# A change to a kernel

A Trainium2 kernel in raw Bass. Each change is traced through the code before it is run; then its result is given, and at the end why.

## The inputs

The reference program's inputs, by name, type and shape:

~~~text
L0_attn_u: float32 [1, 2048, 256]
L0_attn_W_in: float32 [1160, 256]
L0_attn_conv_w: float32 [640, 4]
L0_attn_conv_b: float32 [640]
L0_attn_dt_bias: float32 [8]
L0_attn_A_log: float32 [8]
L0_attn_D_param: float32 [8]
L0_attn_norm_w: float32 [512]
L0_attn_W_out: float32 [256, 512]
L0_ffn_W_q: float32 [256, 128]
L0_ffn_keys: float32 [2, 64, 64]
L0_ffn_down_embed: float32 [512, 256]
L0_ffn_up_embed: float32 [512, 256]
L0_ffn_gate_w: float32 [256, 1024]
L0_ffn_up_w: float32 [256, 1024]
L0_ffn_down_w: float32 [1024, 256]
~~~

## The kernel

This version passes the check below. Parts that the changes do not touch are left out, as marked.

~~~python
import concourse.bass as bass
from concourse import mybir
from contextlib import ExitStack
SEQ, DM, P = 2048, 256, 128
TILES = SEQ // P
GT = 4
BLOCKS = TILES // GT
BT = GT * P
AG = 2
GROUPS = TILES // AG
AT = AG * P
KD = DM // P
INTER = 1024
FC = INTER // P
NKEY, TOPK, NEXP = 64, 8, 512
EC = NEXP // P
XKEYS = NEXP // NKEY
DI, NH, HD, NS, TAPS = 512, 8, 64, 64, 4
CC = DI // P
XBC = DI + 2 * NS
CONVC = XBC // P
CORDER = (CONVC - 1, *range(CONVC - 1))
LN_EPS = 1e-5
# ... lines 24 to 27 left out
def program(nc, A):
    fp32, bf16, f32r = mybir.dt.float32, mybir.dt.bfloat16, mybir.dt.float32r
    i32, u32 = mybir.dt.int32, mybir.dt.uint32
    HI, LO = 0, 1
    ALU, ACT, AX = mybir.AluOpType, mybir.ActivationFunctionType, mybir.AxisListType
    ds = bass.ds
    ctx = ExitStack()
    with ctx:
        def sb(name, shape, dt=fp32):
# ... lines 37 to 43 stand in the diff
        def part(layer, *shape, split=False):
            pool = "workr" if split else "work"
            n = 1
            for d in shape:
                n *= d
            at = used.get((layer, pool), 0)
            used[layer, pool] = at + n
            assert at + n <= WORK[pool], (layer, pool, at + n)
            v = (workr if split else work)[:, at:at + n]
            names = "abcd"[:len(shape)]
            if len(shape) == 1:
                return v
            return v.rearrange(f"p ({' '.join(names)}) -> p {' '.join(names)}", **dict(zip(names, shape)))
        x = sb("x", [P, TILES, DM])
        wq = sb("wq", [P, 2, KD, P], f32r)
        wg = sb("wg", [P, 2, KD, INTER], f32r)
        wu = sb("wu", [P, 2, KD, INTER], f32r)
        wd = sb("wd", [P, 2, FC, DM], f32r)
        de = sb("de", [P, 2, KD, NEXP], f32r)
        ue = sb("ue", [P, 2, EC, DM], f32r)
        keys = sb("keys", [P, P])
        win = part("att", 2, KD, XBC, split=True)
        wz = part("att", 2, KD, DI, split=True)
        wdt = part("att", 2, KD, NH, split=True)
        wo = sb("wo", [P, CC, DM])
        small = sb("small", [P, 49])
        convw = small[:, 0:20].rearrange("p (c k) -> p c k", k=TAPS)
        convb = small[:, 20:25]
        normw = small[:, 25:29]
        dtb, alog, dcol = small[:, 29:37], small[:, 37:45], small[:, 45:49]
        cst = sb("cst", [P, 4, P])
        ident, tri_incl, tri_after, ones = cst[:, 0, :], cst[:, 1, :], cst[:, 2, :], cst[:, 3, :]
        after_hi = sb("after_hi", [P, P], f32r)
        NSEL = NKEY + XKEYS + 1
        sel = sb("sel", [NSEL, EC + 1, P], f32r)
        selb = sb("selb", [NKEY + XKEYS, EC, P], bf16)
        iota = sb("iota", [P, NKEY])
        iotab = sb("iotab", [P, NKEY], bf16)
        negA = sb("negA", [P, NH])
        xn = part("ffn", 2, GT, DM)
        qT = part("ffn", SEQ)
# ... lines 85 to 93 stand in the diff
        rT = part("ffn", BT)
        rtok = part("ffn", GT, P)
        sxy = sb("sxy", [P, 2, GT, TOPK])
        ixy = sb("ixy", [P, 2, GT, TOPK], u32)
        ixyf = sb("ixyf", [P, 2, GT, TOPK])
# ... lines 99 to 129 left out
        xn_a = part("att", AG, DM)
# ... lines 131 to 153 left out
        stage, at = {}, after_norm
# ... lines 155 to 160 left out
        at = WORK["work"] - KD * (DI + NH)
# ... lines 162 to 166 left out
        bank = [ctx.enter_context(nc.psum_tensor(f"bank{n}", [P, 512], fp32)) for n in range(8)]
        in_x = [sem(f"in_x{n}") for n in range(BLOCKS)]
        in_w = {n: sem(f"in_{n}") for n in stage}
        x_there = sem("x_there")
        in_c, in_k, in_o = sem("in_consts"), sem("in_keys"), sem("in_wo")
        w_hi = sem("weights_hi")
        w_lo = {"v": sem("weights_lo_dve"), "p": sem("weights_lo_pool")}
        prep = sem("constants_prepared")
# ... lines 175 to 177 left out
        FFN_SEMS = {
# ... lines 179 to 182 left out
        ATT_SEMS = {
# ... lines 184 to 187 left out
        ffn_s = [{n: sem(f"f{L}_{n}") for names in FFN_SEMS.values() for n in names} for L in range(2)]
        att_s = {n: sem(f"a_{n}") for names in ATT_SEMS.values() for n in names}
# ... lines 190 to 195 left out
        def nth(n):
            return n + CREDIT
        class Chain:
            def __init__(self, eng, s):
                self.eng, self.s, self.before, self.base, self.n = eng, s, 0, 0, 0
            def do(self, ins):
                ins.then_inc(self.s, 1)
                self.n += 1
                return self.n
            def wait(self, n=None):
                self.eng.wait_ge(self.s, self.base + (self.n if n is None else n))
# ... lines 207 to 218 left out
        SPLITS = [("wq", wq, "v"), ("wu", wu, "p"), ("wg", wg, "v"), ("wd", wd, "p"), ("de", de, "v"), ("ue", ue, "p")]
        SPLITS_A = [("win", win, "v"), ("wz", wz, "v"), ("wdt", wdt, "v")]
        UNITS = [("F", n) for n in range(7)] + [("E", 0), ("F", 7), ("E", 1), ("E", 2), ("E", 3)]
        NU = len(UNITS)
# ... lines 223 to 225 left out
        NORDER = (0, 2, 1, 3)
# ... lines 227 to 230 left out
        def full(t):
            return t[tuple(slice(None) for _ in t.shape)]
# ... lines 233 to 238 left out
        def split_lo(eng, unit, who, weights, done):
            for n, (name, t, by) in enumerate(weights):
                if by == who:
                    eng.wait_ge(w_hi, done + n + 1)
                    unit.tensor_tensor(flat(t, LO), stage[name], flat(t, HI).bitcast(fp32), ALU.subtract).then_inc(w_lo[by], 1)
        def wait_split(eng, weights):
            for by, s in w_lo.items():
# ... lines 246 to 268 stand in the diff
            sync.wait_ge(out_sent, 16 * BLOCKS)
        @block.vector
        def _(dve):
            ch = Chain(dve, dve_done)
# ... lines 273 to 276 left out
            def rsqrt(step, var, y, scale):
                vh, w, t, bits = (rs[:, n, 0:var.shape[1]] for n in range(4))
                if step == 0:
                    ch.do(v.tensor_scalar(vh, var, -0.5, None, ALU.mult))
                    return ch.do(v.tensor_scalar(bits.bitcast(i32), var.bitcast(i32), 1, None, ALU.logical_shift_right))
                if step == 1:
                    return ch.do(v.tensor_scalar(w.bitcast(i32), bits.bitcast(i32), -1.0, RSQRT_MAGIC, ALU.mult, ALU.add))
                if step == RSQRT - 1:
                    return ch.do(v.tensor_scalar(y, w, scale, None, ALU.mult))
                if step % 3 == 2:
                    return ch.do(v.tensor_tensor(t, w, w, ALU.mult))
                if step % 3 == 0:
# ... lines 289 to 309 stand in the diff
                                    mv[:, ds(t + g, 1), 0:1].rearrange("p a b -> p (a b)"), rstd[:, ds(t + g, 1)],
                                    ALU.subtract, ALU.mult).then_inc(done, 1)
            def sums_of(t, tiles, done):
                dve.wait_ge(done, nth(t + tiles))
                alone()
                for g in range(tiles):
                    ch.do(v.bn_stats(stats[:, t + g, :], x[:, t + g, :]))
            def sq8(t):
                return t.rearrange("p g (a b) -> p g a b", b=TOPK)
            def routing(i, S, part):
# ... lines 320 to 327 left out
                elif part == 1:
                    ch.wait()
# ... lines 330 to 335 left out
                    v.tensor_tensor(dxy[:, :, :], sxyv[:, :, :], sxyv[:, :, 0:1].to_broadcast([P, 2 * GT, TOPK]),
                                    ALU.subtract).then_inc(S["dxy"], 1)
                elif part == 2:
                    ch.wait()
# ... lines 340 to 343 left out
                    ch.wait()
# ... lines 345 to 347 left out
                elif part == 3:
                    ch.wait()
# ... lines 350 to 352 left out
                    ch.wait()
# ... lines 354 to 370 left out
                elif part == 5:
# ... lines 372 to 384 left out
                    ch.wait()
                    v.tensor_tensor(TT[:, :, NKEY:NKEY + XKEYS], rx[:, :, 0:XKEYS],
                                    zlog[:, :].unsqueeze(2).to_broadcast([P, GT, XKEYS]), ALU.subtract).then_inc(S["tt"], 1)
                else:
# ... lines 389 to 394 left out
                    ch.wait()
# ... lines 396 to 407 left out
            def experts(i, S, c):
# ... lines 409 to 413 left out
                if c == EC - 1:
                    dve.wait_ge(S["ge"], nth(i * (EC + 1) + EC))
                    dve.wait_ge(S["rbps"], nth(i + 1))
                    v.tensor_tensor(E[:, c % 2, :], E[:, c % 2, :], bank[6][:, :], ALU.add).then_inc(S["ge"], 1)
                dve.wait_ge(S["tp"], nth(k))
                v.scalar_tensor_tensor(TP[:, c % 2, :], TP[:, c % 2, :], 1.0, bank[pair("E", c)][:, :], ALU.add, ALU.mult)\
                    .then_inc(S["sp"], 1)
            def query_lo(i, S):
                dve.wait_ge(S["tts"], nth(i + 1))
                v.tensor_tensor(TTs[:, LO, :], bank[6][0:NSEL, :], TTs[:, HI, :].bitcast(fp32), ALU.subtract).then_inc(S["ttl"], 1)
            def step(u, i, S):
                kind, n, j = unit(u, i)
                (hidden if kind == "F" else experts)(j, S, n)
            PARTS = {6: (0,), 7: (1,), 8: (2,), 9: (3,), 10: (4,), 11: (6,), 12: (5,), 13: (7,), 14: (8,), 15: (9,)}
            PARTS0 = {0: (2,), 1: (3,), 2: (4, 6), 3: (5, 7), 4: (8,), 5: (9,)}
# ... lines 429 to 434 stand in the diff
                        for part in PARTS.get(u, ()):
                            routing(i + 1, S, part)
                        if u == QUERIES:
                            query_lo(i + 1, S)
                if not more:
                    finished(i, S, L)
            def finished(i, S, L):
                for g in range(GT):
                    t = i * GT + g
                    if g == 0:
                        dve.wait_ge(S["ecol"], nth(i * EC + EC))
                    v.scalar_tensor_tensor(x[:, t, :], bank[4 + g // 2][:, DM * (g % 2):DM * (g % 2 + 1)], 0.25, x[:, t, :],
# ... lines 447 to 452 stand in the diff
                ch.do(v.tensor_scalar(small[:, 0:25], small[:, 0:25], 0.5, None, ALU.mult))
                for c in range(CC):
                    ch.do(v.tensor_scalar(diagD[:, c, :], ident, dcol[:, c:c + 1], None, ALU.mult))
                v.tensor_copy(after_hi[:, :], tri_after).then_inc(prep, 1)
                v.memset(hist[:, :, :], 0.0).then_inc(prep, 1)
                v.memset(state[:, :], 0.0).then_inc(prep, 1)
                dve.wait_ge(in_w["sel"], 16)
                selw = stage["sel"].rearrange("p (c q) -> p c q", q=P)
                v.tensor_copy(selb[:, :, :], selw[0:NSEL - 1, 0:EC, :]).then_inc(prep, 1)
                v.tensor_copy(sel[:, :, :], selw).then_inc(prep, 1)
                dve.wait_ge(prep, 5)
                ch.wait()
# ... lines 465 to 493 stand in the diff
                    ch.leave(BLOCKS - 1)
# ... lines 495 to 509 stand in the diff
                if step == 0:
                    dve.wait_ge(S["eu"], nth(f + 2))
                    return ch.do(v.tensor_scalar(s1, u1, 2.0, None, ALU.add))
                if step == 1:
                    return ch.do(v.reciprocal(s1, s1))
                if step == 2:
                    return ch.do(v.tensor_tensor(s1, s1, u1, ALU.mult))
                if step == 3:
                    return ch.do(v.tensor_tensor(s2, s1, s1, ALU.mult))
                if step == 4:
                    return ch.do(v.tensor_scalar(pl, s2, 1.0 / (2 * SERIES + 1), None, ALU.mult))
                if step < 4 + SERIES:
                    return ch.do(v.scalar_tensor_tensor(pl, pl, 1.0 / (2 * (4 + SERIES - step) + 1), s2, ALU.add, ALU.mult))
                if step == 4 + SERIES:
                    return ch.do(v.scalar_tensor_tensor(pl, pl, 1.0, s1, ALU.add, ALU.mult))
                if step == 5 + SERIES:
                    return ch.do(v.tensor_scalar(raw, raw, 0.0, None, ALU.max))
                return ch.do(v.scalar_tensor_tensor(dt[:, q, :, :].rearrange("p g h -> p (g h)"), pl, 2.0, raw, ALU.mult, ALU.add))
            def conv(f, q, p, between=None):
                c = CORDER[p]
                dst = xB[:, :] if c == CC else xc[:, q, c, :]
                dve.wait_ge(S["u"], nth(f * CONVC + (p + 1)))
                for k in range(TAPS - 2, -1, -1):
                    if k < TAPS - 2:
                        ch.wait(last)
                    w = v.scalar_tensor_tensor(dst, U[:, p % 2, k:k + AT], convw[:, c, k:k + 1], dst, ALU.mult, ALU.add)
                    if k:
                        last = ch.do(w)
                    else:
                        w.then_inc(S["conv"], 1)
                    if between:
                        between()
            def conv_silu(f, q, p):
                c = CORDER[p]
                dve.wait_ge(S["tc"], nth(f * CONVC + (p + 1)))
                if c < CC:
                    v.scalar_tensor_tensor(xc[:, q, c, :], TC[:, p % 2, :], 1.0, xc[:, q, c, :], ALU.add, ALU.mult).then_inc(S["xc"], 1)
                    return
                ch.do(v.scalar_tensor_tensor(BTt[:, q, :], TC[0:NS, p % 2, :], 1.0, xB[0:NS, :], ALU.add, ALU.mult))
                v.scalar_tensor_tensor(CTt[:, q, :], TC[NS:P, p % 2, :], 1.0, xB[NS:P, :], ALU.add, ALU.mult).then_inc(S["xc"], 1)
            class Steps:
                def __init__(self, step, count, *args):
                    self.step, self.count, self.args, self.n, self.last = step, count, args, 0, None
                def __call__(self):
                    if self.n < self.count:
                        if self.last is not None:
                            ch.wait(self.last)
                        self.last = self.step(self.n, *self.args)
                        self.n += 1
            def lo_of(f, q):
                dve.wait_ge(S["h"], nth(f + 1))
                v.tensor_tensor(hTb[:, q, LO, :], bank[0][:, :], hTb[:, q, HI, :].bitcast(fp32), ALU.subtract).then_inc(S["hl"], 1)
# ... lines 562 to 617 left out
            def group(b, q, front, prev):
# ... lines 619 to 622 left out
                sizes = Steps(softplus, SOFTPLUS if front else 0, f, r)
                def chains():
                    for _ in range(2):
                        sizes()
                        norm()
                if front:
                    dve.wait_ge(S["hps"], nth(f))
# ... lines 630 to 651 left out
                if prev:
                    ch.wait(norm.last)
# ... lines 654 to 656 left out
                if front:
                    conv(f, r, 1, chains)
                    while sizes.n < sizes.count:
                        sizes()
                    ch.wait(sizes.last)
# ... lines 662 to 664 left out
                    conv(f, r, 2)
# ... lines 666 to 669 left out
            def rest_of_front(f, q):
                conv_silu(f, q, 1)
                for p in (3, 4):
                    conv(f, q, p)
                    conv_silu(f, q, p - 1)
# ... lines 675 to 687 stand in the diff
            step_sizes(0, 0)
            step_sizes_lo(0, 0)
            conv(0, 0, 2)
            rest_of_front(0, 0)
            scan_in(1)
            group(0, 0, True, False)
            with dve.Fori(0, GROUPS // 2 - 1) as j:
                ch.enter(j, 2 * (FRONT + PREV))
                group(j * 2 + 1, 1, True, True)
# ... lines 697 to 702 stand in the diff
                norm()
            ch.wait()
            residual(GROUPS - 1)
            dve.wait_ge(S["x1"], nth(TILES))
            ffn(1)
        @block.scalar
        def _(act):
# ... lines 710 to 716 left out
            def hidden_hi(i, S, f):
# ... lines 718 to 720 left out
                s.activation(gus[:, HI, f % 2, :], gu[:, f % 2, :], ACT.Copy).then_inc(S["guh"], 1)
            def experts(i, S, c):
# ... lines 723 to 726 left out
                act.wait_ge(S["pps"], nth(k))
                s.activation(TP[:, c % 2, :], bank[pair("E", c)][:, :], ACT.Tanh, scale=0.5).then_inc(S["tp"], 1)
            def experts_hi(i, S, c):
# ... lines 730 to 732 left out
                s.activation(coefs[:, HI, c % 2, :], coef[:, c % 2, :], ACT.Copy).then_inc(S["coh"], 1)
            def scores(i, S, part):
                if part == 0:
                    act.wait_ge(S["rps"], nth(i + 1))
                    act.wait_ge(S["rtps"], nth(i))
                    s.activation(rT[:, :], bank[6][:, :], ACT.Copy).then_inc(S["rT"], 1)
                elif part == 1:
                    act.wait_ge(S["rtps"], nth(i + 1))
                    act.wait_ge(S["tt"], nth(i))
                    s.activation(rtok[:, :, :].rearrange("p g k -> p (g k)"), bank[7][:, :], ACT.Copy).then_inc(S["rtok"], 1)
                elif part == 2:
                    act.wait_ge(S["dxy"], nth(i + 1))
                    s.activation(exy[:, :, :], dxy[:, :, :], ACT.Exp).then_inc(S["exy"], 1)
                elif part == 3:
                    act.wait_ge(S["zs"], nth(i + 1))
                    s.activation(zlog[:, :], zsum[:, :], ACT.Ln).then_inc(S["zlog"], 1)
                else:
                    act.wait_ge(S["ttps"], nth(i + 1))
                    act.wait_ge(S["rbps"], nth(i))
                    s.activation(TTs[:, HI, :], bank[6][0:NSEL, :], ACT.Copy).then_inc(S["tts"], 1)
                    act.wait_ge(S["ddps"], nth(i + 1))
                    act.wait_ge(S["dps"], nth(i * EC))
                    s.activation(DDs[:, :], bank[7][0:NSEL - 1, :], ACT.Copy).then_inc(S["dds"], 1)
            SCORES = {6: (1,), 8: (2,), 11: (3,), QUERIES: (4,)}
            SCORES0 = {0: (2,), 3: (3,), 5: (4,)}
            def step(u, i, S):
                kind, n, j = unit(u, i)
                before = unit(u - 1, i) if u else None
                if before and before[0] == "F":
                    hidden_hi(before[2], S, before[1])
# ... lines 763 to 773 stand in the diff
                if not more:
# ... lines 775 to 808 stand in the diff
                    s.activation(flat(t, HI), stage[name], ACT.Copy).then_inc(w_hi, 1)
# ... lines 810 to 817 stand in the diff
                s.activation(hTb[:, q, HI, :], bank[0][:, :], ACT.Copy).then_inc(S["h"], 1)
            def conv_in(f, q, p):
                c = CORDER[p]
                act.wait_ge(S["conv"], nth(f * CONVC + (p - 1)))
                s.activation(U[:, p % 2, 0:TAPS - 1], hist[:, c, :], ACT.Copy).then_inc(S["hist"], 1)
                act.wait_ge(S["pps"], nth(f * CONVC + (p + 1)))
                s.activation(U[:, p % 2, TAPS - 1:], bank[p % 2][:, 0:AT], ACT.Copy).then_inc(S["hist"], 1)
                act.wait_ge(S["ydps"], nth((f - 1) * AG))
                s.activation(xB[:, :] if c == CC else xc[:, q, c, :], bank[p % 2][:, 0:AT], ACT.Identity,
                             bias=convb[:, c:c + 1], scale=convw[:, c, TAPS - 1:TAPS]).then_inc(S["hist"], 1)
                act.wait_ge(S["hist"], nth(f * (3 * CONVC) + (3 * p + 1)))
                s.activation(hist[:, c, :], bank[p % 2][:, AT - TAPS + 1:AT], ACT.Copy).then_inc(S["u"], 1)
            def conv_tanh(f, q, p):
                c = CORDER[p]
                act.wait_ge(S["conv"], nth(f * CONVC + (p + 1)))
                act.wait_ge(S["xc"], nth(f * CONVC + (p - 1)))
                s.activation(TC[:, p % 2, :], xB[:, :] if c == CC else xc[:, q, c, :], ACT.Tanh).then_inc(S["tc"], 1)
# ... lines 835 to 844 left out
            def tokens(k):
                act.wait_ge(S["xps"], nth(k))
                act.wait_ge(S["xdt"], nth(k - 1))
                s.activation(xtok[:, :], bank[2][:, :], ACT.Copy).then_inc(S["xt"], 1)
                act.wait_ge(S["cbm"], nth(k))
                act.wait_ge(S["stps"], nth(k - 1))
                s.activation(Btok[:, :], bank[7][:, P:P + NS], ACT.Copy).then_inc(S["bt"], 1)
            def gated_t(k):
                act.wait_ge(S["ytps"], nth(k))
                act.wait_ge(S["ss"], nth(k))
                s.activation(ygT[:, :, :].rearrange("p c t -> p (c t)"), bank[2][:, :], ACT.Copy).then_inc(S["yt"], 1)
            def output(k, b, g):
                act.wait_ge(S["ops"], nth(k))
                act.wait_ge(S["x1"], nth(b * AG))
                s.activation(obuf[:, g, :], bank[3][:, 0:DM], ACT.Copy).then_inc(S["o"], 1)
# ... lines 860 to 863 left out
            def sizes(f):
                act.wait_ge(S["ab"], nth(f + 1))
                s.activation(sp[:, 2, :], sp[:, 1, :], ACT.Exp, scale=-1.0).then_inc(S["eu"], 1)
# ... lines 867 to 932 left out
        def _(pool):
# ... lines 934 to 950 left out
            def ffn_block(i, S):
                for u, (kind, n) in enumerate(UNITS):
                    if u:
                        lo(u - 1, i, S)
                    if kind == "E":
                        coefficients(i, S, n)
                lo(NU - 1, i, S)
# ... lines 958 to 982 left out
            def decayed(k, q, g):
                pool.wait_ge(S["offps"], nth(k))
                pool.wait_ge(S["state"], nth(k - 1))
                gp.tensor_tensor(hb(state[:, :]), hb(state[:, :]), per_head(decays[0:NS, q, 2, g, :], NS), ALU.mult).then_inc(S["dec"], 1)
# ... lines 987 to 1003 left out
        def _(pe):
            credit(pe, "pe")
            def mm(out, pairs):
                for n, (lhsT, rhs) in enumerate(pairs):
                    last = nc.tensor.matmul(out, lhsT, rhs, start=n == 0, stop=n == len(pairs) - 1)
                return last
            def transposes(outs_ins):
                for o, t in outs_ins:
                    n = t.shape[0]
                    last = nc.tensor.transpose(o, t, ident[0:n, 0:n])
                return last
            def split3(lhsT, rhs):
                return [(lhsT(a), rhs(b)) for a, b in ((HI, HI), (HI, LO), (LO, HI))]
            def cols(t, g):
# ... lines 1018 to 1048 stand in the diff
            def raw_scores(i, S):
                pe.wait_ge(S["dds"], nth(i))
                pe.wait_ge(S["ttl"], nth(i))
                mm(bank[6][:, :], [(keys[:, :], qT[:, ds(i * BT, BT)])]).then_inc(S["rps"], 1)
            def token_scores(i, S):
                pe.wait_ge(S["rT"], nth(i + 1))
                transposes([(cols(bank[7], g), cols(rT, g)) for g in range(GT)]).then_inc(S["rtps"], 1)
            def queries(i, S):
                pe.wait_ge(S["tt"], nth(i + 1))
                pe.wait_ge(S["ge"], nth(i * (EC + 1)))
                pe.wait_ge(S["rtok"], nth(i + 1))
                transposes([(cols(bank[6][0:NSEL, :], g), TT[:, g, :]) for g in range(GT)]).then_inc(S["ttps"], 1)
                pe.wait_ge(S["dd"], nth(i * GT + GT))
                transposes([(cols(bank[7][0:NSEL - 1, :], g), DD[:, g, :]) for g in range(GT)]).then_inc(S["ddps"], 1)
            def accumulate(u, i, S):
# ... lines 1064 to 1067 left out
                else:
                    pe.wait_ge(S["col"], nth(j * EC + (n + 1)))
                    lhs, w, s = coefs, ue, S["ecol"]
                if u % NU == 0:
                    pe.wait_ge(S["out"], nth(j * GT))
                for g in range(GT):
                    o = bank[4 + g // 2][:, DM * (g % 2):DM * (g % 2 + 1)]
                    for m, (lhsT, rhs) in enumerate(split3(lambda a: cols(lhs[:, a, n % 2, :], g), lambda b: w[:, b, n, :])):
                        last = nc.tensor.matmul(o, lhsT, rhs, start=u % NU == 0 and m == 0 and g % 2 == 0,
                                                stop=u == NU - 1 and m == 2, skip_group_check=True)
                last.then_inc(s, 1)
            def products(u, i, S, more):
                kind, n, j = unit(u, i)
                b = pair(kind, n)
                before, m = UNITS[(u - 2) % NU]
                back = j - 1 if u % NU < 2 else j
                if before == "F":
                    pe.wait_ge(S["gu"], nth(back * FC + (m + 1)))
# ... lines 1086 to 1092 stand in the diff
                            lambda q: cols(w[:, q, k, :], n), lambda q: h(q, k))]).then_inc(S[s], 1)
                    return
                if n == 0:
                    pe.wait_ge(S["ttl"], nth(j + 1))
                    pe.wait_ge(S["dds"], nth(j + 1))
                    if more:
                        pe.wait_ge(S["rtok"], nth(j + 2))
                mm(bank[b + 1][:, :], [(sel[:, n, :], TTs[:, w, :]) for w in (HI, LO)]).then_inc(S["lps"], 1)
                if n >= 2:
                    pe.wait_ge(S["ge"], nth(j * (EC + 1) + (n - 1)))
                mm(bank[6 + n % 2][:, :], [(selb[:, n, :], DDs[:, :])]).then_inc(S["dps"], 1)
                mm(bank[b][:, :], [p for k in range(KD) for p in split3(
                    lambda q: cols(de[:, q, k, :], n), lambda q: h(q, k))]).then_inc(S["pps"], 1)
                if n == EC - 1:
                    pe.wait_ge(S["ge"], nth(j * (EC + 1) + n))
                    mm(bank[6][:, :], [(sel[:, EC, :], TTs[:, w, :]) for w in (HI, LO)]).then_inc(S["rbps"], 1)
            def ffn_block(i, S, more):
                if more:
                    raw_scores(i + 1, S)
                for u in range(START, NU + START * more):
                    products(u, i, S, more)
                    if more and u == START:
                        token_scores(i + 1, S)
                    accumulate(u - LAG, i, S)
                    if more and u == QUERIES:
                        queries(i + 1, S)
                if not more:
# ... lines 1120 to 1126 stand in the diff
            pe.wait_ge(prep, 5 + CC)
            def hk(q, w, k, g=None):
                return hTb[:, q, w, AT * k:AT * (k + 1)] if g is None else hTb[:, q, w, AT * k + P * g:AT * k + P * (g + 1)]
            def transposed(f):
                pe.wait_ge(S["xn"], nth(f * AG + AG))
                pe.wait_ge(S["u"], nth(f * CONVC))
                transposes([(cols(bank[0], AG * k + g), cols(xn_a[:, g, :], k)) for k in range(KD) for g in range(AG)])\
                    .then_inc(S["hps"], 1)
            def raw_dt(f, q):
                pe.wait_ge(S["hl"], nth(f + 1))
                pe.wait_ge(S["o"], nth((f - 1) * AG))
                for g in range(AG):
                    last = mm(bank[3][:, NH * g:NH * (g + 1)], [p for k in range(KD) for p in split3(
                        lambda w: hk(q, w, k, g), lambda w: wdt[:, w, k, :])])
                last.then_inc(S["dtps"], 1)
            def project(f, q, p):
# ... lines 1143 to 1145 left out
                mm(bank[p % 2][:, 0:AT], [m for k in range(KD) for m in split3(
                    lambda w: cols(win[:, w, k, :], CORDER[p]), lambda w: hk(q, w, k))]).then_inc(S["pps"], 1)
            def sums(f, q):
# ... lines 1149 to 1151 left out
                for n, w in enumerate((tri_incl, tri_after, ones)):
                    last = mm(bank[3][:, AG * NH * n:AG * NH * (n + 1)], [(w, arow)])
                last.then_inc(S["cums"], 1)
            def gate(k, q, g):
                pe.wait_ge(S["sz"], nth(k - 1))
                mm(bank[1][:, :], [p for m in range(KD) for p in split3(
                    lambda w: hk(q, w, m, g), lambda w: wz[:, w, m, :])]).then_inc(S["zps"], 1)
            def decay_sums(k, g):
# ... lines 1160 to 1162 left out
                for n in range(2):
                    mm(bank[4 + n][:, :], [(after_hi[:, :], adiag[:, g, w, 512 * n:512 * (n + 1)])
                                           for w in (HI, LO)]).then_inc(S["segps"], 1)
# ... lines 1166 to 1184 left out
            def within(k, q, g):
# ... lines 1186 to 1191 left out
                for h in range(NH):
                    last = nc.tensor.matmul(bank[6][:, HD * h:HD * (h + 1)], Lx[:, g, h, :], xdt[:, g, HD * h:HD * (h + 1)],
# ... lines 1194 to 1256 left out
def kernel(**inputs):
# ... lines 1258 to 1276 left out
    sel = np.zeros((NKEY + XKEYS + 1, EC + 1, P), f32)
# ... lines 1278 to 1291 left out
    A = {n: nc.dram_tensor(f"in_{n}", a.shape, mybir.dt.from_np(a.dtype), kind="ExternalInput").ap()
         for n, a in arrays.items()}
    A["out"] = nc.dram_tensor("out", (1, SEQ, DM), mybir.dt.float32, kind="ExternalOutput").ap()
# ... lines 1295 to 1297 left out
~~~

## The check

Each version is built for the chip and then run in the instruction-level simulator with its race detector on. The run must end, and the outputs must be finite and agree with the reference within bounds. A version can fail by a data race, a semaphore race, a deadlock, NaN or inf, wrong values, a read of memory that it has not written, or a refusal by the build. The simulator fills memory that was never written with NaN and refuses most reads of bytes that still belong to an earlier tile. The race detector takes semaphore waits and drains, with what follows from them, as order. Queue order serves between TensorE's matmuls and transposes, except in the row-tile case below; on another engine it does not order a compute instruction's write after an earlier compute instruction's read, whatever the distance. It also counts as data races, when nothing orders them, two engines on one PSUM bank and 32-partition quadrant, reads included; two matmuls from different row tiles of one tiling mode into one bank and quadrant; and two Pool instructions in which different Q7 cores both read or both write the same 16 partitions, the cores being counted from each operand's start partition. A wait on an engine's compute instruction covers its earlier compute instructions. Most reads of SBUF or PSUM bytes last written under another tensor's name are refused, padding included.

## Change 1, to the kernel above

~~~diff
--- before.py
+++ after.py
@@ -37,7 +37,7 @@
             return ctx.enter_context(nc.sbuf_tensor(name, shape, dt))
         def sem(name):
             return ctx.enter_context(nc.semaphore(name))
-        WORK = {"work": 13820, "workr": 13312}
+        WORK = {"work": 13800, "workr": 13312}
         work = sb("work", [P, WORK["work"]])
         workr = sb("workr", [P, WORK["workr"]], f32r)
         used = {}
@@ -85,9 +85,9 @@
         stats = sb("stats", [P, TILES, 6])
         mv = sb("mv", [P, TILES, 2])
         rs = sb("rs", [P, 4, TILES])
-        varc = sb("varc", [P, TILES])
+        varc = sb("varc", [P, 2 * TILES])
         rstd = sb("rstd", [P, TILES])
-        hT = part("ffn", 2, KD, SEQ, split=True)
+        hT = part("ffn", BLOCKS, 2, KD, BT, split=True)
         after_norm = used["ffn", "work"]
         TG = part("ffn", 2, BT)
         gu = part("ffn", 2, BT)
@@ -246,23 +246,30 @@
                 eng.wait_ge(s, len([w for w in weights if w[2] == by]))
         @block.sync
         def _(sync):
-            for n in range(BLOCKS):
+            def load(name):
+                sync.dma_start(stage[name], A[name].rearrange("p a b -> p (a b)")).then_inc(in_w[name], 16)
+            def load_x(n):
                 sync.dma_start(x[:, GT * n:GT * (n + 1), :], xv[:, GT * n:GT * (n + 1), :]).then_inc(in_x[n], 16)
+            load_x(NORDER[0])
+            load_x(NORDER[1])
             for name, t in CONSTS:
                 sync.dma_start(full(t), A[name]).then_inc(in_c, 16)
             sync.dma_start(keys[:, :], A["keys"]).then_inc(in_k, 16)
-            for name, dst in stage.items():
-                if name not in ("win", "wz", "wdt"):
-                    sync.dma_start(dst, A[name].rearrange("p a b -> p (a b)")).then_inc(in_w[name], 16)
+            for name in ("wq", "sel", "wu"):
+                load(name)
+            load_x(NORDER[2])
+            load_x(NORDER[3])
+            for name in ("wg", "wd", "de", "ue"):
+                load(name)
             sync.dma_start(wo[:, :, :], A["wo"]).then_inc(in_o, 16)
-            for n in range(BLOCKS):
+            for n in NORDER:
                 sync.wait_ge(in_x[n], 16)
                 sync.sem_inc(x_there, 1)
             sync.wait_ge(w_hi, len(SPLITS))
             wait_split(sync, SPLITS)
             sync.wait_ge(ffn_s[0]["hps"], nth(BLOCKS * KD))
             for name in ("win", "wz", "wdt"):
-                sync.dma_start(stage[name], A[name].rearrange("p a b -> p (a b)")).then_inc(in_w[name], 16)
+                load(name)
             with sync.Fori(0, BLOCKS) as i:
                 sync.wait_ge(ffn_s[1]["out"], nth(i * GT + GT))
                 sync.dma_start(ov[:, ds(i * GT, GT), :], x[:, ds(i * GT, GT), :]).then_inc(out_sent, 16)
@@ -289,21 +296,35 @@
                     return ch.do(v.tensor_tensor(t, t, vh, ALU.mult))
                 return ch.do(v.scalar_tensor_tensor(w, t, 1.5, w, ALU.add, ALU.mult))
             RSQRT = 2 + 3 * 3 + 1
-            def layer_stats(first):
-                if first:
-                    for t in range(TILES):
-                        if t % GT == 0:
-                            dve.wait_ge(x_there, t // GT + 1)
-                        ch.do(v.bn_stats(stats[:, t, :], x[:, t, :]))
+            TSETS = {"even": [0, 1, 2, 3, 8, 9, 10, 11], "odd": [4, 5, 6, 7, 12, 13, 14, 15],
+                     "most": list(range(12)), "last": list(range(12, 16))}
+            def pick(t, tset):
+                if tset in ("even", "odd"):
+                    return t.rearrange("p (s b g) -> p b s g", b=2, g=GT)[:, int(tset == "odd"), :, :]
+                tiles = TSETS[tset]
+                return t[:, tiles[0]:tiles[-1] + 1].rearrange("p (s g) -> p s g", g=GT)
+            FACTOR = RSQRT + 3
+            def factor(step, tset):
+                n = len(TSETS[tset])
+                if step == 0:
+                    for t in TSETS[tset]:
+                        last = ch.do(v.bn_aggr(mv[:, t, :], stats[:, t, :]))
+                    return last
+                if step == 1:
+                    return ch.do(v.tensor_scalar(varc[:, 0:n].rearrange("p (s g) -> p s g", g=GT), pick(mv[:, :, 1], tset),
+                                                 LN_EPS, None, ALU.add))
+                if step < FACTOR - 1:
+                    return rsqrt(step - 2, varc[:, 0:n], varc[:, TILES:TILES + n], 1.0)
+                return ch.do(v.tensor_copy(pick(rstd[:, :], tset), varc[:, TILES:TILES + n].rearrange("p (s g) -> p s g", g=GT)))
+            def factors(tset):
                 ch.wait()
-                for t in range(TILES):
-                    ch.do(v.bn_aggr(mv[:, t, :], stats[:, t, :]))
-                ch.wait()
-                ch.do(v.tensor_scalar(varc[:, :], mv[:, :, 1], LN_EPS, None, ALU.add))
-                for step in range(RSQRT):
-                    ch.wait()
-                    rsqrt(step, varc[:, :], rstd[:, :], 1.0)
-                ch.wait()
+                for step in range(FACTOR):
+                    factor(step, tset)
+                    ch.wait()
+            def first_sums(n):
+                dve.wait_ge(x_there, n + 1)
+                for g in range(GT):
+                    ch.do(v.bn_stats(stats[:, GT * NORDER[n] + g, :], x[:, GT * NORDER[n] + g, :]))
             def normalized(t, xn, tiles, done):
                 for g in range(tiles):
                     v.tensor_scalar(xn[:, g, :], x[:, ds(t + g, 1), :].rearrange("p a d -> p (a d)"),
@@ -429,6 +450,8 @@
             def ffn_block(i, S, more, L):
                 for u in range(START, NU + START * more):
                     step(u, i, S)
+                    if L == 0 and not more and u == NU - 3:
+                        next_layer()
                     if u == NU + LAG - 1:
                         finished(i, S, L)
                     if more:
@@ -447,6 +470,28 @@
                                            ALU.mult, ALU.add).then_inc(S["out"], 1)
                 if L == 0:
                     sums_of(i * GT, GT, S["out"])
+            def next_layer():
+                split_lo(dve, v, "v", SPLITS_A, len(SPLITS))
+                dve.wait_ge(in_o, 16)
+                for k in range(CC):
+                    v.tensor_scalar(wo[:, k, :], wo[:, k, :], normw[:, k:k + 1], None, ALU.mult).then_inc(prep, 1)
+                dve.wait_ge(att_s["eu"], nth(1))
+                ch.do(v.tensor_scalar(negA[:, :], negA[:, :], -1.0, None, ALU.mult))
+                factors("most")
+                wait_split(dve, SPLITS + SPLITS_A)
+                normalized(0, xn_a, AG, att_s["xn"])
+            def start(L):
+                if L == 0:
+                    first_sums(0)
+                    first_sums(1)
+                factors("even")
+                for n in (0, 1):
+                    normalized(NORDER[n] * GT, xn[:, n, :, :], GT, ffn_s[L]["xn"])
+            def transposed_lo(S, n):
+                for k in range(KD):
+                    dve.wait_ge(S["h"], nth(n * KD + k + 1))
+                    v.tensor_tensor(hT[:, NORDER[n], LO, k, :], bank[2 * (n % 2) + k][:, :],
+                                    hT[:, NORDER[n], HI, k, :].bitcast(fp32), ALU.subtract).then_inc(S["hl"], 1)
             def constants():
                 dve.wait_ge(in_c, 16 * len(CONSTS))
                 ch.do(v.tensor_copy(iotab[:, :], iota[:, :]))
@@ -465,29 +510,33 @@
                 split_lo(dve, v, "v", SPLITS[:1], 0)
             def ffn(L):
                 S = ffn_s[L]
-                layer_stats(L == 0)
-                if L == 0:
+                if L == 0:
+                    start(0)
                     constants()
-                for n, i in enumerate(NORDER):
+                transposed_lo(S, 0)
+                transposed_lo(S, 1)
+                if L == 0:
+                    for n in (2, 3):
+                        first_sums(n)
+                factors("odd")
+                for n in (2, 3):
                     dve.wait_ge(S["hps"], nth((n - 1) * KD))
-                    normalized(i * GT, xn[:, n % 2, :, :], GT, S["xn"])
-                    if n % 2:
-                        for m in (n - 1, n):
-                            for k in range(KD):
-                                dve.wait_ge(S["h"], nth(m * KD + k + 1))
-                                v.tensor_tensor(hT[:, LO, k, BT * NORDER[m]:BT * (NORDER[m] + 1)], bank[2 * (m % 2) + k][:, :],
-                                                hT[:, HI, k, BT * NORDER[m]:BT * (NORDER[m] + 1)].bitcast(fp32), ALU.subtract)\
-                                    .then_inc(S["hl"], 1)
-                if L == 0:
-                    split_lo(dve, v, "v", SPLITS[1:], 1)
-                    wait_split(dve, SPLITS)
-                for part in (0, 1):
-                    routing(0, S, part)
+                    normalized(NORDER[n] * GT, xn[:, n % 2, :, :], GT, S["xn"])
+                if L == 0:
+                    split_lo(dve, v, "v", SPLITS[2:3], 2)
+                    wait_split(dve, SPLITS[:4])
+                routing(0, S, 0)
+                transposed_lo(S, 2)
+                transposed_lo(S, 3)
+                routing(0, S, 1)
                 for u in range(START):
                     step(u, 0, S)
                     for part in PARTS0[u]:
                         routing(0, S, part)
                 query_lo(0, S)
+                if L == 0:
+                    split_lo(dve, v, "v", SPLITS[4:5], 4)
+                    wait_split(dve, SPLITS)
                 with dve.Fori(0, BLOCKS - 1) as i:
                     ch.enter(i, ROUTE + (GT if L == 0 else 0))
                     ffn_block(i, S, True, L)
@@ -495,15 +544,6 @@
                 ffn_block(BLOCKS - 1, S, False, L)
             ffn(0)
             S = att_s
-            dve.wait_ge(ffn_s[0]["out"], nth(TILES))
-            split_lo(dve, v, "v", SPLITS_A, len(SPLITS))
-            dve.wait_ge(in_o, 16)
-            for k in range(CC):
-                v.tensor_scalar(wo[:, k, :], wo[:, k, :], normw[:, k:k + 1], None, ALU.mult).then_inc(prep, 1)
-            dve.wait_ge(S["eu"], nth(1))
-            ch.do(v.tensor_scalar(negA[:, :], negA[:, :], -1.0, None, ALU.mult))
-            ch.wait()
-            layer_stats(False)
             raw, ab, u1, s1, s2, pl = (sp[:, n, :] for n in range(6))
             SOFTPLUS = 5 + (SERIES - 1) + 3
             def softplus(step, f, q):
@@ -675,13 +715,18 @@
                 conv_silu(f, q, 4)
             FRONT = CONVC * (TAPS - 2) + SOFTPLUS + 1
             PREV = 1 + RSQRT + 1 + AG
-            normalized(0, xn_a, AG, S["xn"])
             lo_of(0, 0)
             raw_dt(0)
-            sizes = Steps(softplus, SOFTPLUS, 0, 0)
-            conv(0, 0, 0, sizes)
-            conv(0, 0, 1, sizes)
+            sizes, last_factors = Steps(softplus, SOFTPLUS, 0, 0), Steps(factor, FACTOR, "last")
+            def chains():
+                for _ in range(2):
+                    sizes()
+                    last_factors()
+            conv(0, 0, 0, chains)
+            conv(0, 0, 1, chains)
             conv_silu(0, 0, 0)
+            while last_factors.n < FACTOR:
+                chains()
             while sizes.n < sizes.count:
                 sizes()
             ch.wait(sizes.last)
@@ -697,6 +742,7 @@
                 group(j * 2 + 2, 0, True, True)
                 ch.leave(GROUPS // 2 - 1)
             group(GROUPS - 1, 1, False, True)
+            start(1)
             dve.wait_ge(S["ss"], nth(TILES))
             norm = Steps(variance, RSQRT + 1, 1)
             while norm.n < norm.count:
@@ -763,11 +809,14 @@
                 (hidden if kind == "F" else experts)(j, S, n)
                 if before and before[0] == "E":
                     experts_hi(before[2], S, before[1])
-            def ffn_block(i, S, more):
+            def ffn_block(i, S, more, L):
                 if more:
                     scores(i + 1, S, 0)
                 for u in range(START, NU + START * more):
                     step(u, i, S)
+                    if L == 0 and not more and u == NU - 5:
+                        act.wait_ge(S["pps"], nth(i * EC))
+                        split_hi(SPLITS_A)
                     if more:
                         for part in SCORES.get(u, ()):
                             scores(i + 1, S, part)
@@ -775,34 +824,42 @@
                     experts_hi(i, S, EC - 1)
             def ffn(L):
                 S = ffn_s[L]
-                if L == 0:
-                    split_hi(SPLITS[:1])
-                for n in range(0, BLOCKS, 2):
-                    for m in (n, n + 1):
-                        for k in range(KD):
-                            act.wait_ge(S["hps"], nth(m * KD + k + 1))
-                            s.activation(hT[:, HI, k, BT * NORDER[m]:BT * (NORDER[m] + 1)], bank[2 * (m % 2) + k][:, :], ACT.Copy)\
-                                .then_inc(S["h"], 1)
-                    if n and L == 0:
-                        split_hi(SPLITS[1:])
-                    for m in (n, n + 1):
-                        side, at = NORDER[m] // (BLOCKS // 2), BT * (NORDER[m] % (BLOCKS // 2))
-                        act.wait_ge(S["qps"], nth(m + 1))
-                        qv = qT[NS * side:NS * (side + 1), :].rearrange("p (m two) -> p two m", two=2)
-                        for half in range(2):
-                            s.activation(qv[:, half, at:at + BT], bank[4 + m % 2][NS * half:NS * (half + 1), :], ACT.Copy)\
-                                .then_inc(S["q"], 1)
-                if L == 0:
-                    wait_split(act, SPLITS)
-                for part in (0, 1):
-                    scores(0, S, part)
+                def transposed_hi(n):
+                    for k in range(KD):
+                        act.wait_ge(S["hps"], nth(n * KD + k + 1))
+                        s.activation(hT[:, NORDER[n], HI, k, :], bank[2 * (n % 2) + k][:, :], ACT.Copy).then_inc(S["h"], 1)
+                def query(n):
+                    side, at = NORDER[n] // (BLOCKS // 2), BT * (NORDER[n] % (BLOCKS // 2))
+                    act.wait_ge(S["qps"], nth(n + 1))
+                    qv = qT[NS * side:NS * (side + 1), :].rearrange("p (m two) -> p two m", two=2)
+                    for half in range(2):
+                        s.activation(qv[:, half, at:at + BT], bank[4 + n % 2][NS * half:NS * (half + 1), :], ACT.Copy).then_inc(S["q"], 1)
+                if L == 0:
+                    split_hi(SPLITS[:2])
+                transposed_hi(0)
+                transposed_hi(1)
+                query(0)
+                query(1)
+                if L == 0:
+                    split_hi(SPLITS[2:4])
+                    wait_split(act, SPLITS[:4])
+                scores(0, S, 0)
+                transposed_hi(2)
+                transposed_hi(3)
+                scores(0, S, 1)
+                query(2)
+                query(3)
+                if L == 0:
+                    split_hi(SPLITS[4:])
                 for u in range(START):
                     step(u, 0, S)
                     for part in SCORES0.get(u, ()):
                         scores(0, S, part)
+                if L == 0:
+                    wait_split(act, SPLITS)
                 with act.Fori(0, BLOCKS - 1) as i:
-                    ffn_block(i, S, True)
-                ffn_block(BLOCKS - 1, S, False)
+                    ffn_block(i, S, True, L)
+                ffn_block(BLOCKS - 1, S, False, L)
             def split_hi(weights):
                 for name, t, _ in weights:
                     act.wait_ge(in_w[name], 16)
@@ -810,8 +867,6 @@
             act.wait_ge(in_c, 16 * len(CONSTS))
             s.activation(negA[:, :], alog, ACT.Exp).then_inc(att_s["eu"], 1)
             ffn(0)
-            act.wait_ge(ffn_s[0]["out"], nth(TILES))
-            split_hi(SPLITS_A)
             S = att_s
             def hi_of(f, q):
                 act.wait_ge(S["hps"], nth(f + 1))
@@ -1018,31 +1073,43 @@
                 return t[:, P * g:P * (g + 1)]
             def ffn(L):
                 S = ffn_s[L]
-                for n in range(0, BLOCKS, 2):
-                    for m in (n, n + 1):
-                        pe.wait_ge(S["xn"], nth((m + 1) * GT))
-                        for k in range(KD):
-                            pe.wait_ge(S["hl"], nth((m - 2) * KD + k + 1))
-                            transposes([(cols(bank[2 * (m % 2) + k], g), cols(xn[:, m % 2, g, :], k)) for g in range(GT)])\
-                                .then_inc(S["hps"], 1)
-                    for m in (n, n + 1):
-                        if m == 0 and L == 0:
-                            pe.wait_ge(w_lo["v"], 1)
-                        pe.wait_ge(S["hl"], nth(m * KD + KD))
-                        pe.wait_ge(S["q"], nth((m - 1) * 2))
-                        mm(bank[4 + m % 2][:, :], [p for k in range(KD) for p in split3(
-                            lambda w: wq[:, w, k, :], lambda w: hT[:, w, k, BT * NORDER[m]:BT * (NORDER[m] + 1)])]).then_inc(S["qps"], 1)
+                def transposed(n):
+                    pe.wait_ge(S["xn"], nth((n + 1) * GT))
+                    for k in range(KD):
+                        pe.wait_ge(S["hl"], nth((n - 2) * KD + k + 1))
+                        transposes([(cols(bank[2 * (n % 2) + k], g), cols(xn[:, n % 2, g, :], k)) for g in range(GT)])\
+                            .then_inc(S["hps"], 1)
+                def query(n):
+                    pe.wait_ge(S["hl"], nth(n * KD + KD))
+                    pe.wait_ge(S["q"], nth((n - 1) * 2))
+                    mm(bank[4 + n % 2][:, :], [p for k in range(KD) for p in split3(
+                        lambda w: wq[:, w, k, :], lambda w: hT[:, NORDER[n], w, k, :])]).then_inc(S["qps"], 1)
+                transposed(0)
+                transposed(1)
+                if L == 0:
+                    pe.wait_ge(w_lo["v"], 1)
+                query(0)
+                query(1)
                 if L == 0:
                     pe.wait_ge(in_k, 16)
-                    wait_split(pe, SPLITS)
-                pe.wait_ge(S["q"], nth(2 * BLOCKS))
+                pe.wait_ge(S["q"], nth(4))
                 raw_scores(0, S)
+                transposed(2)
+                transposed(3)
                 token_scores(0, S)
+                query(2)
+                query(3)
+                if L == 0:
+                    wait_split(pe, SPLITS[:4])
+                    pe.wait_ge(prep, 5)
                 for u in range(START):
                     products(u, 0, S, True)
                     if u >= LAG:
                         accumulate(u - LAG, 0, S)
                 queries(0, S)
+                pe.wait_ge(S["q"], nth(2 * BLOCKS))
+                if L == 0:
+                    wait_split(pe, SPLITS)
                 with pe.Fori(0, BLOCKS - 1) as i:
                     ffn_block(i, S, True)
                 ffn_block(BLOCKS - 1, S, False)
@@ -1086,7 +1153,7 @@
                 else:
                     pe.wait_ge(S["sp"], nth(back * EC + (m + 1)))
                 def h(w, k):
-                    return hT[:, w, k, ds(j * BT, BT)]
+                    return hT[:, ds(j, 1), w, k, :].rearrange("p a t -> p (a t)")
                 if kind == "F":
                     for w, o, s in ((wg, b, "gps"), (wu, b + 1, "ups")):
                         mm(bank[o][:, :], [p for k in range(KD) for p in split3(
@@ -1120,7 +1187,6 @@
                     for u in range(NU - LAG, NU):
                         accumulate(u, i, S)
             pe.wait_ge(in_c, 16 * len(CONSTS))
-            pe.wait_ge(prep, 5)
             ffn(0)
             S = att_s
             wait_split(pe, SPLITS + SPLITS_A)
~~~

### Trace

1. Hunks in order.
- `WORK["work"]` 13820 to 13800.
- `varc` doubles to 32 columns; `hT` becomes [BLOCKS, 2, KD, BT] in `workr`.
- Sync: load order changes; `x_there` follows `NORDER`.
- `layer_stats` is replaced by `factor`, `factors`, `first_sums` on tile sets.
- DVE `ffn_block` calls `next_layer()` in the last layer-0 block at u = 9.
- New `next_layer`, `start`, `transposed_lo`.
- DVE `ffn` prologue is reordered, with partial `split_lo` and `wait_split`.
- The DVE block after `ffn(0)` goes, with `dve.wait_ge(ffn_s[0]["out"], nth(TILES))`.
- `last_factors` is interleaved in `conv`; `start(1)` follows the last group.
- ACT: `split_hi(SPLITS_A)` moves to u = 7 of the last block; prologue reordered; its `out` wait goes.
- PE: prologue reordered, `h` reads the new `hT`, the `prep` 5 wait moves.

2. Space. `varc` gains 16 fp32 (64 bytes), `work` loses 20 (80 bytes). `hT` stays 4·2·2·512 = 8192 elements. The `work` parts are in omitted lines, so the assert cannot be summed.

3. Tile sets. `NORDER` = (0, 2, 1, 3). `first_sums(0)` and `(1)` cover tiles 0-3 and 8-11, which is "even"; `pick` with `(s b g)`, b=2, g=4, index 0 gives the same tiles. `x_there` counts 1, 2 are blocks 0 and 2. "most" has n = 12: `varc[:, 16:28]` fits in 32. `factors` puts `ch.wait()` between steps.

4. Does the early `raw_scores(0)` read unwritten `qT`? It reads `qT[:, 0:512]` after `S["q"]` reaches `nth(4)`. `query(0)` has side 0, at 0; `query(1)` has block 2, side 1, at 0. With `(m two)`, m in 0..511 writes columns 0..1023 on partitions 0-63 and 64-127. Four increments cover the read.

5. Prologue deadlock? PE `transposed(2)` needs `xn` `nth(12)`; DVE emits it after `hps` `nth(2)`, already given. Pool's lo of `wd` needs `w_hi` 4, from ACT `split_hi(SPLITS[2:4])` after `query(1)`, which needs `hl` `nth(4)` and `w_lo["v"]` 1, both from DVE. DVE `split_lo(SPLITS[2:3], 2)` waits `w_hi` 3 = `wg`, correct; `SPLITS[4:5], 4` waits 5 = `de`. `wait_split(SPLITS[:4])` is v 2, p 2. DVE `routing(0, S, 0)` now precedes `transposed_lo(S, 2)`; its lines are left out, and it needs `rtok`, which PE gives before `query(2)` waits on `hl`. The printed waits form no cycle.

6. Banks 0-3 after the prologue. `products(0)` follows `query(3)`, which waits `hl` `nth(8)`, so the transposed banks are read out. Bank 5 is written by `query(3)` and read by ACT `query(3)`; `accumulate(0)` writes banks 4 and 5. The old `pe.wait_ge(S["q"], nth(2 * BLOCKS))` before `raw_scores` now stands after `queries(0)`. `accumulate` waits on the lo of the unit, downstream of ACT `hidden_hi`, which ACT issues after `query(3)`. A wait on that instruction covers ACT's earlier ones, so the chain closes it.

7. Moved writes of the attention weights. `win`, `wz`, `wdt` are `part("att", ..., split=True)`, starting at offset 0 of `workr`: `win` 2·2·640 = 2560, `wz` 2048, `wdt` 32, so elements 0..4639. `hT` is the first printed ffn part in `workr`, 2048 elements per block: block 0 at 0..2047, block 1 to 4095, block 2 to 6143. So the weights overlay blocks 0, 1 and part of 2, never block 3 (6144..8191). ACT waits `S["pps"]` `nth(i * EC)` = `nth(12)`, the last E product of block 2, the last PE read of `hT` block 2. DVE's `split_lo` waits `w_hi` 7, 8, 9, behind it. That is ordered.

8. The staging for `win`, `wz`, `wdt` is loaded after `hps` `nth(8)` and `wait_split(sync, SPLITS)`, unchanged; ACT waits `in_w[name]`. `w_hi` counts 6 before, so `done` = 6 matches. With `at = WORK["work"] - KD * (DI + NH)` = 12760, `wz` and `wdt` are staged in 12760..13799; the rest of the placement is left out.

9. `normalized(0, xn_a, ...)` moved into the last layer-0 block. `xn_a = part("att", AG, DM)` is, by the printed lines, the first att part of `work`: 0..511. The ffn side has `xn` at 0..2047, last read by PE transposes (`hps` `nth(8)`), which DVE has behind it through `h`. `qT` starts at 2048. No live ffn data lies in 0..511. It reads `x` tiles 0-1 and `rstd`; `sums_of` waited `out` for blocks 0-2 (`finished(2)` runs at u = NU+LAG-1 of loop trip 2), so "most" has stats for tiles 0-11. `rstd` and `mv` are overwritten after layer-0 `normalized` reads, which PE's `xn` wait and DVE's later `h` waits cover.

10. PE `transposed(0)` of attention writes bank 0 after `xn` `nth(2)`. Before, `xn` came after `out` `nth(16)`. Now it comes at DVE u = 9. Which bank does DVE `experts` read at u = 10, 11? `pair` is left out. PE reaches attention after `accumulate(11)`, which waits `col` `nth(16)`, downstream of DVE `sp` and ACT `tp` of the last expert; banks 0-3 reads are complete. Banks 4, 5 are still read by `finished(3)`; attention writes them in `decay_sums`, whose waits are left out, but `raw_dt` waits `hl`, given by DVE `lo_of(0,0)` after `finished(3)`. ACT `hi_of` writes `hTb` in `workr` above 4640, overlaying `hT` blocks 2, 3 or later parts; it waits `hps`, a PE instruction after all layer-0 matmuls. Covered.

11. `last_factors`. Step 0 runs `bn_aggr` on `stats` tiles 12-15, written by `sums_of` in `finished(3)`. `Steps` starts with `last` None, so step 0 has no wait of its own. In `chains` the order is `sizes()` 0, `last_factors()` 0, so no `ch.wait` precedes it either. Between the `bn_stats` and it stand `lo_of(0, 0)`, `raw_dt(0)`, and `conv`'s wait on `S["u"]`. `lo_of` increments `hl` after the `bn_stats`; PE `raw_dt` waits `hl`; softplus step 0 waits `eu` `nth(2)`, from ACT `sizes`, which waits `ab`, a later DVE instruction. That covers the `bn_stats`. `softplus` uses `sp`, not `rs`. The final `rstd` copy: FACTOR = 15, SOFTPLUS = SERIES + 7. If softplus ends first, `ch.wait(sizes.last)` misses the copy; tiles 12-15 are normalized only deep in the loop, after `ch.wait(norm.last)`. `variance` writes `rs` after group waits on later chain values.

12. `start(1)`. It runs after `group(7)`, whose `prev` does the residual of group 6 (tiles 12-13); "even" needs tiles up to 11. It writes `xn` at `work` 0..2047 while PE, ACT and DVE still finish group 7. `xn_a` covers 0..511; att parts in 512..2047 are declared in omitted lines, so their liveness cannot be shown. It uses `rs` between `group(7)` and `variance`, bracketed by `ch.wait()`; `group` waits `norm.last` before its residual.

13. Weighing. No printed line gives a certain fault. The riskiest accesses are `start(1)` writing `xn` over live attention buffers, which rests on omitted layout, and the early weight split over `hT`, closed by `act.wait_ge(S["pps"], nth(i * EC))`. A pass is forecast, with a data race the likeliest alternative.

Verdict before the run: it passes the check (chance of passing: 57 in 100).

### Result

The version failed with a data race.

~~~text
PsumBankConflict: PSUM bank conflict (core 0): PE WRITE(bank3) and the earlier Activation READ(bank3) both use PSUM bank 3, partitions 0-31, and nothing orders them: the earlier instruction is Activation instruction #522 and engine PE is only synchronized with Activation instructions through #521.
Prior Instruction I-3514 : ACT Activation wait:S[a_x1]>=18 out=[dt.float32@work_set+12234:[[13800, 128], [1, 256]]] in=[dt.float32@bank3_set:[[512, 128], [1, 256]], 0, 1, 0] func=ActivationFunctionType.Copy  update:S[a_o]++1
Current Instruction I-5919 :  PE Matmult wait:S[f1_hl]>=4 out=[dt.float32@bank3_set:[[512, 128], [1, 128]]] in=[dt.float32@cst_set:[[512, 128], [1, 128]], dt.float32@work_set+1152:[[13800, 128], [1, 128]]] start_tensor_calc=True stop_tensor_calc=True is_transpose=True tile_size=(128, 128) tile_position=(0, 0) 
~~~

## Trying a fix

PE's current write is a transpose into bank 3 that waits `f1_hl` >= 4, so it is `transposed(1)` of `ffn(1)`, k = 1: source offset 1152 is 1024 + 128 in `xn`. The earlier read is ACT's `output` copy of bank 3 to `obuf`. Its `a_x1` >= 18 is `nth(14)` with a credit of 4, hence the last group. PE is ordered only through #521, one short. Formerly `xn` for layer 1 followed `residual(GROUPS - 1)` and the wait for `x1` `nth(TILES)`; the residual likely waited for `o`. The new `start(1)` gives `xn` before that residual. A repair must order the last output copy before bank 3 is reused. A PE wait for all TILES counts of `att_s["o"]` before `transposed(1)` does this and keeps the early `start(1)`; `transposed(0)` uses only banks 0 and 1.

~~~diff
--- before.py
+++ after.py
@@ -1086,4 +1086,6 @@
                         lambda w: wq[:, w, k, :], lambda w: hT[:, NORDER[n], w, k, :])]).then_inc(S["qps"], 1)
                 transposed(0)
+                if L == 1:
+                    pe.wait_ge(att_s["o"], nth(TILES))
                 transposed(1)
                 if L == 0:
~~~

`output` raises `o` once per tile, so `nth(TILES)` covers the last bank 3 read and every earlier ACT instruction. That copy needs `ops` from earlier PE work and the residual of group 6, both ahead of the new wait, so no cycle is expected. Later banks follow the same wait. The remaining risk is a hidden fault in layer 1, such as `xn` or `qT` over attention buffers in left-out lines, or statistics of the last tiles. A pass is more likely than not. Chance of passing: 77 in 100.

The patched version passed the check.

The run confirms that the wait for the last output copy orders the reuse of bank 3; the patched version was not run on a chip. This cures the fault. The transpose into bank 3 could not rightly overlap the last copy, so that overlap is no loss; the transpose into bank 2 waits too, though the message names only bank 3. The early `start(1)` and `transposed(0)` stay. The residual's wait for `o` was a guess at left-out lines, marked likely.

## Why change 1 failed

Two engines on one PSUM bank and quadrant need a semaphore between them, by the message and the Trainium skill's "PSUM — Partial Sum Buffer". Before the change, DVE's program order, with `normalized` after the last residual, likely supplied it through left-out lines. A chip is exposed too (not run): that page reports status 1004 and wrong read data on a collision, and an early transpose overwrites unread output.

The trace in hindsight. Step 12 visited `start(1)` but checked only its own accesses: "It writes `xn` at `work` 0..2047 while PE, ACT and DVE still finish group 7". It never followed the `ffn_s[L]["xn"]` increments to the PE instructions they release.

Step 10 asked that question at the boundary from layer 0 to attention ("Before, `xn` came after `out`") and did not repeat it for layer 1, so banks 0-3 were never checked where `ffn(1)` begins.

The printed code pointed to the gap, though it could not settle it, since PE's lines at the end of the attention are left out. The `hl` waits in `transposed(1)` are `nth(-1)` and `nth(0)`, met by credit, and no printed PE wait in the failing `ffn` names an attention semaphore.

Step 13 did not name bank 3 among the risks; it ranked the `xn` write over attention buffers and the early weight split. The patched version keeps that `xn` write and passes. Step 5 has a slip that does not touch the failure: PE's `token_scores` increments `rtps`, and `rtok` comes from ACT `scores(0, S, 1)`, not from PE.

To carry over. When a producer is hoisted above the end of the previous phase, follow its semaphore increments to every instruction they now release early. List the PSUM banks and SBUF bytes those instructions touch, and find the order, by a wait, a drain or a chain of waits, behind each conflicting access of the previous phase (between TensorE's matmuls and transposes queue order serves, except in the row-tile case); a wait met by initial credit orders nothing.
